# A change to a kernel

A Trainium2 kernel in raw Bass. Each change is traced through the code before it is run; then its result is given, and at the end why.

## The inputs

From the reference program:

~~~python
kernel_name = 'mk_recurrent_d1_jaxref_r8_b968c3'
_drawn_inputs = setup_inputs
def setup_inputs(seed: int=0):
    np.random.seed(seed)
    _w = jnp.asarray
    def _L0_attn_setup():
        import jax, jax.numpy as jnp
        import numpy as np
        H, P, N, DM = (32, 64, 64, 128)
        DI = H * P
        TH = H * (N // 2)
        DPROJ = 2 * DI + 2 * N + H + TH + H
        def _rms(x, w, eps=1e-05):
            return x * jax.lax.rsqrt(jnp.mean(x * x, -1, keepdims=True) + eps) * w
        key = jax.random.key(seed)
        ks = jax.random.split(key, 5)
        return {'u': jax.random.normal(ks[0], (2, 256, DM), jnp.float32), 'in_proj_w': jax.random.normal(ks[1], (DPROJ, DM), jnp.float32) * (1.0 / np.sqrt(DM)), 'dt_bias': jax.random.normal(ks[2], (H,), jnp.float32), 'A_log': jnp.log(jax.random.uniform(ks[3], (H,), jnp.float32, 1.0, 16.0)), 'D': jnp.ones((H,), jnp.float32), 'B_norm_w': jnp.ones((N,), jnp.float32), 'C_norm_w': jnp.ones((N,), jnp.float32), 'B_bias': jnp.ones((H, N), jnp.float32), 'C_bias': jnp.ones((H, N), jnp.float32), 'norm_w': jnp.ones((DI,), jnp.float32), 'out_proj_w': jax.random.normal(ks[4], (DM, DI), jnp.float32) * (1.0 / np.sqrt(DI))}
    _L0_attn_in = _L0_attn_setup()
    def _L0_ffn_setup():
        import jax, jax.numpy as jnp
        import numpy as np
        FP8_E4M3_MAX = 448.0
        def fake_quant_fp8(t):
            amax = jnp.max(jnp.abs(t))
            scale = FP8_E4M3_MAX / jnp.maximum(amax, 1e-12)
            q = (t * scale).astype(jnp.float8_e4m3fn).astype(jnp.float32)
            return q / scale
        key = jax.random.key(seed)
        k1, k2, k3 = jax.random.split(key, 3)
        d_in, d_out = (128, 128)
        x = jax.random.normal(k1, (4, 1024, d_in), dtype=jnp.float32)
        weight = jax.random.normal(k2, (d_out, d_in), dtype=jnp.float32) * (1.0 / np.sqrt(d_in))
        bias = jax.random.normal(k3, (d_out,), dtype=jnp.float32) * 0.01
        return {'x': x, 'weight': weight, 'bias': bias}
    _L0_ffn_in = _L0_ffn_setup()
    _d = {'L0_attn_u': _L0_attn_in['u'], 'L0_attn_in_proj_w': _L0_attn_in['in_proj_w'], 'L0_attn_dt_bias': _L0_attn_in['dt_bias'], 'L0_attn_A_log': _L0_attn_in['A_log'], 'L0_attn_D': _L0_attn_in['D'], 'L0_attn_B_norm_w': _L0_attn_in['B_norm_w'], 'L0_attn_C_norm_w': _L0_attn_in['C_norm_w'], 'L0_attn_B_bias': _L0_attn_in['B_bias'], 'L0_attn_C_bias': _L0_attn_in['C_bias'], 'L0_attn_norm_w': _L0_attn_in['norm_w'], 'L0_attn_out_proj_w': _L0_attn_in['out_proj_w'], 'L0_ffn_weight': _L0_ffn_in['weight'], 'L0_ffn_bias': _L0_ffn_in['bias']}
    _x0 = _d['L0_attn_u']
    _d['L0_attn_u'] = jax.random.normal(jax.random.fold_in(jax.random.key(seed), 1), (4, 1024, 128), dtype=_x0.dtype)
    del _x0
    return _d
def setup_inputs(seed=0):
    import zlib
    import numpy as np
    out = dict(_drawn_inputs(seed))
    spreads = {'L0_attn_D': (1.0, 0.6),
     'L0_attn_B_norm_w': (1.0, 0.6),
     'L0_attn_C_norm_w': (1.0, 0.6),
     'L0_attn_B_bias': (1.0, 0.6),
     'L0_attn_C_bias': (1.0, 0.6),
     'L0_attn_norm_w': (1.0, 0.2)}
    factors = {'L0_ffn_bias': 8.0}
    for name, (base, spread) in spreads.items():
        noise = np.random.default_rng([zlib.crc32(name.encode()), seed]).standard_normal(out[name].shape)
        drawn = base * np.exp(spread * noise) if base else spread * noise
        out[name] = jnp.asarray(drawn.astype(out[name].dtype))
    for name, factor in factors.items():
        out[name] = (out[name] * factor).astype(out[name].dtype)
    return out
~~~

## The kernel

This version passes the check below. Parts that the changes do not touch are left out, as marked.

~~~python
from contextlib import ExitStack
import concourse.bass as bass
from concourse import mybir
F32 = mybir.dt.float32
BF16 = mybir.dt.bfloat16
FP8 = mybir.dt.float8e4
ALU = mybir.AluOpType
ACT = mybir.ActivationFunctionType
AX = mybir.AxisListType
P = 128
H, HD, N, DM = 32, 64, 64, 128
DI = H * HD
BATCH, L = 4, 1024
TOK = BATCH * L
NC = TOK // P
CS = 4
ST = CS * P
NS = TOK // ST
NQ = H // 4
NP = H // 2
SPB = L // ST
EPS = 1e-5
# ... lines 23 to 27 left out
def bcast(ap, shape):
    return ap.to_broadcast(shape)
def prepare(nc, keep, dram, scratch):
    u, w_in, dt_bias, a_log, d_skip, b_norm, c_norm, b_bias, c_bias, norm_w, w_out, ffn_w, ffn_b = dram
    xn_d, tc_d, bc_d = scratch
    K = keep
    with ExitStack() as ctx:
        def sb(name, shape, dt=F32):
            return ctx.enter_context(nc.sbuf_tensor(name, shape, dt))
        def sem(name):
            return ctx.enter_context(nc.semaphore(name))
        ps = [ctx.enter_context(nc.psum_tensor(f"a_ps{i}", [P, 512], F32)) for i in range(7)]
        ps_bf = ctx.enter_context(nc.psum_tensor("a_psbf", [P, 4, P], BF16))
        big = sb("a_big", [P, NC * P])
        tmp = sb("a_tmp", [P, NC * P])
        xnT = sb("a_xnT", [P, TOK])
        tcT = sb("a_tcT", [P, TOK])
        ones = K["ones"]
        one_row = sb("a_one_row", [P, 1024])
        stage2 = sb("a_stage2", [P, 11 * P])
# ... lines 48 to 50 left out
        rowb = sb("a_rowb", [P, 3 * H + P + 2 * N])
# ... lines 52 to 54 left out
        mats = sb("a_mats", [P, 3, P])
        st32 = sb("a_st32", [P, 8, 2 * NC])
        cb1 = sb("a_cb1", [H, N])
# ... lines 58 to 69 stand in the diff
        w_v = sem("a_w_v")
        w_a = sem("a_w_a")
# ... lines 72 to 77 stand in the diff
        for_act = sem("a_for_act")
        a_m = sem("a_a_m")
        block = ctx.enter_context(nc.Block())
        zx_nat = tmp[:].rearrange("p (a m) -> p a m", a=NC)
        wo_nat = tcT[:, 0:DI]
        ident = K["ident"]
        @block.sync
        def _(sp):
            sp.dma_start(big[:].rearrange("p (c m) -> p c m", c=NC),
                         u.rearrange("b (c p) m -> p (b c) m", p=P)).then_inc(loaded[0], 16)
            sp.dma_start(zx_nat, w_in[0:2 * DI].rearrange("(a p) m -> p a m", p=P)).then_inc(loaded[1], 16)
            o = 2 * DI
            sp.dma_start(stage2[:, 0:P], w_in[o:o + P]).then_inc(loaded[2], 16)
            o += P
            sp.dma_start(stage2[0:H, 9 * P:10 * P], w_in[o:o + H]).then_inc(loaded[2], 16)
            sp.dma_start(stage2[:, P:9 * P].rearrange("p (a m) -> p a m", a=8),
                         w_in[o + H:o + H + 1024].rearrange("(a p) m -> p a m", p=P)).then_inc(loaded[2], 16)
            sp.dma_start(stage2[H:2 * H, 9 * P:10 * P], w_in[o + H + 1024:o + 2 * H + 1024]).then_inc(loaded[2], 16)
            sp.dma_start(stage2[:, 10 * P:11 * P], ffn_w).then_inc(loaded[2], 16)
            sp.dma_start(wo_nat, w_out).then_inc(loaded[3], 16)
            sp.dma_start(prm[0:16, :], norm_w.rearrange("(a p) -> a p", p=P)).then_inc(loaded[4], 16)
            for i, bias in enumerate((b_bias, c_bias)):
                r = 16 + 32 * i
                sp.dma_start(prm[r:r + 16, :], bias.rearrange("(q a) n -> q (a n)", a=2)).then_inc(loaded[4], 16)
                src = bias.rearrange("(q a) (f j) -> q a f j", a=2, f=2)
                dst = prm[r + 16:r + 32, :].rearrange("q (a f j) -> q a f j", a=2, f=2)
                for f in range(2):
# ... lines 105 to 110 stand in the diff
                at += n
            sp.wait_ge(v_m, 2)
            sp.dma_start(xn_d.rearrange("s p t -> p s t"), xnT[:].rearrange("p (s t) -> p s t", s=NS)).then_inc(stored, 16)
            sp.dma_start(tc_d.rearrange("s p t -> p s t"), tcT[:].rearrange("p (s t) -> p s t", s=NS)).then_inc(stored, 16)
            sp.wait_ge(v_m, 5)
            sp.dma_start(bc_d.rearrange("s p t -> p s t"), tmp[:].rearrange("p (s t) -> p s t", s=NS)).then_inc(stored, 16)
            sp.wait_ge(stored, 48)
        @block.gpsimd
        def _(pool):
            n = [0]
            def link(ins):
# ... lines 122 to 132 stand in the diff
            link(nc.gpsimd.memset(K["zeros_bf"][:], 0.0))
            link(nc.gpsimd.memset(mats[:], 0.0))
            link(nc.gpsimd.affine_select(out=mats[:, 0, :], in_=one_row[:, 0:P], compare_op=ALU.is_ge, fill=0.0, base=0,
# ... lines 136 to 149 left out
            link(nc.gpsimd.memset(K["cols"][:, 0:1], PI / 2))
            link(nc.gpsimd.memset(K["cols"][:, 1:2], MAGIC))
            link(nc.gpsimd.memset(K["goes_on"][:], 1.0))
# ... lines 153 to 159 stand in the diff
        groups.append([stage2[:, 0:P], stage2[0:2 * H, 9 * P:10 * P], stage2[:, 10 * P:11 * P], prm[0:80, :]])
        for g in range(2):
            groups.append([stage2[:, (1 + 4 * g + i) * P:(2 + 4 * g + i) * P] for i in range(4)])
        for g in range(4):
            groups.append([wo_nat[:, (4 * g + i) * P:(4 * g + i + 1) * P] for i in range(4)])
        groups.append([cbn[:, :]])
# ... lines 166 to 177 stand in the diff
                    pe.wait_ge(w_v if g % 2 == 0 else w_a, (g - 4) // 2 + 1)
                for i, src in enumerate(srcs):
# ... lines 180 to 185 stand in the diff
            pe.wait_ge(w_a, NG // 2)
            for g in range(8):
                if g >= 4:
                    pe.wait_ge(w_v if g % 2 == 0 else w_a, NG // 2 + (g - 4) // 2 + 1)
                for i in range(4):
# ... lines 191 to 203 stand in the diff
                        last = nc.tensor.matmul(ps[g % 4][:, i * P:i * P + P], xnT[:, c * P:c * P + P], wbc[:],
                                                start=True, stop=True)
                    else:
                        c = 8 * (g - 8) + i
                        last = nc.tensor.matmul(ps[g % 4][:, i * 64:i * 64 + 64], xnT[:, c * P:c * P + P], wdl[:],
# ... lines 209 to 222 stand in the diff
                last.then_inc(w_t, 1)
            pe.wait_ge(v_m, 5)
            for c in range(NC):
                last = nc.tensor.matmul(ps[c // 16][:, (c % 16) * H:(c % 16 + 1) * H], tmp[:, c * P:c * P + P], cbT[:],
                                        start=True, stop=True)
            last.then_inc(pe_m, 1)
            pe.wait_ge(v_m, 6)
# ... lines 230 to 232 left out
            last.then_inc(pe_m, 1)
            pe.wait_ge(v_m, 7)
# ... lines 235 to 238 left out
            last.then_inc(pe_m, 1)
            pe.wait_ge(v_m, 8)
            for g in range(8):
                if g >= 1:
                    pe.wait_ge(v_m, 8 + g)
                for i in range(4):
                    last = nc.tensor.transpose(ps_bf[0:3 * H, i, :], cum3[:, 4 * g + i, :], K["ident_bf"][:])
                last.then_inc(pe_m, 1)
# ... lines 247 to 257 left out
        def _(dve):
            n = [0]
            def link(ins):
                n[0] += 1
                ins.then_inc(dch, 1)
                dve.wait_ge(dch, n[0])
            def rsqrt_refined(r, v, t):
                link(nc.vector.tensor_tensor(t, r, r, ALU.mult))
                link(nc.vector.tensor_tensor(t, t, v, ALU.mult))
                link(nc.vector.tensor_scalar(t, t, -0.5, 1.5, ALU.mult, ALU.add))
                link(nc.vector.tensor_tensor(r, r, t, ALU.mult))
# ... lines 269 to 275 stand in the diff
                if g == 10:
                    nc.vector.tensor_scalar(K["w_th"][:, 512:1024], b[:], 0.15915494309189535, None, ALU.mult).then_inc(w_v, 1)
                elif g in (12, 14):
# ... lines 279 to 282 left out
                    dve.sem_inc(w_v, 1)
                else:
                    outs = weight_out(g, nc.vector.tensor_copy)
# ... lines 286 to 315 stand in the diff
                link(nc.vector.tensor_tensor_scan(tcT[:, b * L:(b + 1) * L], one_row[:], xnT[:, b * L:(b + 1) * L],
                                                  0.0, ALU.mult, ALU.add))
            dve.sem_inc(v_m, 1)
            link(nc.vector.tensor_copy(K["sel_pair"][:].rearrange("k (h d) -> k h d", d=64),
                                       bcast(K["sel"][:].unsqueeze(2), [3 * H, H, 64])))
# ... lines 321 to 348 stand in the diff
            dve.wait_ge(a_m, 2)
# ... lines 350 to 367 stand in the diff
            link(nc.vector.tensor_tensor(v3[0], dlv[:, :, 0:H], one_h(0), ALU.add))
            link(nc.vector.tensor_scalar(s[1][:], s[0][:], -1.0, None, ALU.mult))
            link(nc.vector.tensor_tensor(s[1][:], s[1][:], s[0][:], ALU.min))
            nc.vector.tensor_copy(v3[3], dlv[:, :, H:2 * H]).then_inc(for_act, 1)
            dve.wait_ge(a_m, 3)
# ... lines 373 to 401 stand in the diff
                link(nc.vector.tensor_tensor(K["dec"][:, a:b], ps[4 + i][:], s[0][:, a:b], ALU.subtract))
            dt3 = K["dtot"][:].rearrange("p (c r) -> p c r", r=NP)
            for i in range(2):
                for j in range(2):
                    q = slice(64 * j, 64 * j + 64)
                    link(nc.vector.tensor_copy(dt3[q, 16 * i:16 * i + 16, :],
                                               ps[4 + i][q, :].rearrange("p (c r j) -> p c r j", r=NP, j=2)[:, :, :, j]))
            c0 = s[0][:].rearrange("p (c h) -> p c h", h=H)
            for i in range(3):
                part = cum3[:, :, H * i:H * i + H]
                link(nc.vector.tensor_copy(part, c0))
# ... lines 413 to 419 stand in the diff
                link(nc.vector.tensor_tensor(s[3][:, a:b], s[3][:, a:b], ps[i][:], ALU.mult))
            cc3 = K["cc"][:].rearrange("p (c h) -> p c h", h=H)
# ... lines 422 to 428 stand in the diff
        def _(act):
            n = [0]
            def link(ins):
# ... lines 432 to 438 stand in the diff
                if g == 9:
                    nc.scalar.mul(K["w_th"][:, 0:512], b[:], 0.15915494309189535).then_inc(w_a, 1)
                elif g in (11, 13):
                    act.wait_ge(w_v, 5)
                    a0 = 4 * (g - 11)
                    for i in range(4):
                        link(nc.scalar.activation(K["w_o"][:, (a0 + i) * P:(a0 + i + 1) * P], b[:, i * P:i * P + P],
                                                  ACT.Copy, scale=K["prmT"][:, a0 + i:a0 + i + 1]))
# ... lines 447 to 472 stand in the diff
def units(nc, K, scratch):
    xn_d, tc_d, bc_d = scratch
    with ExitStack() as ctx:
        def sb(name, shape, dt=F32):
            return ctx.enter_context(nc.sbuf_tensor(name, shape, dt))
        def sem(name):
            return ctx.enter_context(nc.semaphore(name))
        def bank(name):
            return ctx.enter_context(nc.psum_tensor(name, [P, 512], F32))
# ... lines 482 to 489 left out
        xns = sb("xns", [P, ST])
# ... lines 491 to 510 left out
        tc_loaded, xn_loaded, bc_loaded, z_loaded = sem("tc_loaded"), sem("xn_loaded"), sem("bc_loaded"), sem("z_loaded")
        dup = [sem("dup0"), sem("dup1")]
        u_ready, bt_ready, x_ready, eb_ready = sem("u_ready"), sem("bt_ready"), sem("x_ready"), sem("eb_ready")
        st_ready, z_ready, out_ready, ssq_ready = sem("st_ready"), sem("z_ready"), sem("out_ready"), sem("ssq_ready")
        d_ready, s_ready, y_ready = sem("d_ready"), sem("s_ready"), sem("y_ready")
        e_ready, m_ready = sem("e_ready"), sem("m_ready")
        rounded, turned, absd = sem("rounded"), sem("turned"), sem("absd")
        sin_ready = sem("sin_ready")
        part_ready, rot_ready = sem("part_ready"), sem("rot_ready")
        ebs_ready, ce_ready = sem("ebs_ready"), sem("ce_ready")
        xk_ready, bw_ready = sem("xk_ready"), sem("bw_ready")
        th_ready, sz_ready, yt_ready, sq_ready = sem("th_ready"), sem("sz_ready"), sem("yt_ready"), sem("sq_ready")
# ... lines 523 to 528 stand in the diff
        T1, T2, T3, T4, T8 = NQ, 2 * NQ, 3 * NQ, 4 * NQ, 8 * NQ
        @block.sync
        def _(sp):
# ... lines 532 to 548 left out
            sp.dma_start(xns[:], xn_d[0]).then_inc(xn_loaded, 16)
# ... lines 550 to 574 left out
        def _(pe):
# ... lines 576 to 587 left out
                    last = nc.tensor.transpose(R[p][:, c * P:c * P + P], rot[:, q % 2, p, 0, c * P:c * P + P], K["ident"][:])
# ... lines 589 to 642 left out
            with pe.Fori(0, NS) as t:
                for q in range(NQ):
# ... lines 645 to 648 left out
                    pe.wait_ge(bw_ready, at(T2, t, 2 * q + 1))
                    angles(q + 2)
                    if q == 0:
                        pe.wait_ge(ssq_taken, at(1, t, 0))
                    exponents(t, q, t, 2)
                    scores(t, q, 2)
                    pe.wait_ge(bw_ready, at(T2, t, 2 * q + 2))
# ... lines 656 to 661 left out
                                                        start=True, stop=True)
                    last.then_inc(st_ready, 1)
# ... lines 664 to 669 stand in the diff
                    x_by_token((q + 1) % NQ, 0)
                    row_exponents(t, q, 1)
                    if q > 0:
                        project(t, q - 1, (0, 1))
                    pe.wait_ge(hch, at(9 * NQ, t, 9 * q + 9))
                    x_by_token((q + 1) % NQ, 1)
# ... lines 676 to 679 left out
                    for p in range(2):
                        pe.wait_ge(xk_ready, at(T2, t, 2 * q + 2 + p + 1))
                        w = K["w_zx"][:, (2 * q + p) * P:(2 * q + p + 1) * P]
                        nc.tensor.matmul(R[p][:], w, xnz[:], start=True, stop=True).then_inc(z_ready, 1)
                    for p in range(2):
                        pe.wait_ge(m_ready, at(T4, t, 4 * q + 2 * p + 2))
                        pe.wait_ge(ce_ready, at(T2, t, 2 * q + p + 1))
                        pe.wait_ge(yt_ready, at(T2, t, 2 * q - 1 + p))
                        for c in range(CS):
                            k = slice(c * P, c * P + P)
                            nc.tensor.matmul(Yp[p][:, k], xc[:, par, c, 128 * p:128 * p + 128], K["ident"][:],
                                             start=True, stop=False, is_transpose=True, skip_group_check=True)
# ... lines 692 to 701 left out
                    for p in range(2):
                        pe.wait_ge(sz_ready, at(T2, t, 2 * q + p + 1))
# ... lines 704 to 707 left out
                project(t, NQ - 1, range(CS))
                pe.wait_ge(sqa_ready, at(T2, t, T2))
                pe.wait_ge(e_ready, at(T4, t, T4 + 2))
                for c in range(CS):
                    last = nc.tensor.matmul(Dp[:, c:c + 1], sqa[:, c * P:c * P + P], K["ones"][:, 0:1],
                                            start=True, stop=True)
# ... lines 714 to 720 stand in the diff
                dve.wait_ge(sin_ready, at(T3, t, 3 * q))
                nc.vector.scalar_tensor_tensor(out=ang[:], in0=rnd[:], scalar=MAGIC, in1=R[0][:],
                                               op0=ALU.subtract, op1=ALU.subtract).then_inc(turned, 1)
            def x_scaled(t, q, tt, i):
                dve.wait_ge(x_ready, at(T2, t, 2 * q + i + 1))
                dve.wait_ge(y_ready, at(T2, t, 2 * q - 2))
                for dst, f in ((xk, "kk"), (xc, "cc")):
# ... lines 728 to 732 left out
                last.then_inc(xk_ready, 1)
            def rotation(t, q, p, w, f):
                pair = (q % NQ) * 2 + p
                col = K["prmT"][:, 16 * (1 + 2 * w + f) + pair:16 * (1 + 2 * w + f) + pair + 1]
                if w == 0 and f == 0:
                    dve.wait_ge(dup[p], t * (DUP * NQ) + DUP * (q + 1))
                    if q % NQ == 0 and p == 0:
                        dve.wait_ge(bc_loaded, (t + (q // NQ + 1)) * BC_LOADS)
# ... lines 741 to 769 left out
            with dve.Fori(0, NS) as t:
                def state(q, c):
                    dve.wait_ge(hch, at(9 * NQ, t, 9 * q + 1 + 2 * c))
                    for p in range(2):
                        dst = hs[:, c + 1, p, :] if c < CS - 1 else K["carry"][:, 2 * q + p, :]
# ... lines 775 to 777 left out
                for q in range(NQ):
# ... lines 779 to 801 left out
                    for p in range(2):
                        dve.wait_ge(th_ready, at(T2, t, 2 * q + p + 1))
                        nc.vector.scalar_tensor_tensor(out=th[:, p, :], in0=th[:, p, :], scalar=1.0, in1=R[p][:],
                                                       op0=ALU.add, op1=ALU.mult).then_inc(sz_ready, 1)
                    for p in range(2):
                        dve.wait_ge(sz_ready, at(T2, t, 2 * q + p + 1))
                        dve.wait_ge(y_ready, at(T2, t, 2 * q + p + 1))
                        dve.wait_ge(out_ready, at(T1, t, q))
# ... lines 810 to 815 stand in the diff
                nc.vector.tensor_copy(K["ssq"][:, bass.ds(t * CS, CS)], Dp[:, 0:CS]).then_inc(ssq_taken, 1)
                dve.wait_ge(out_ready, at(T1, t, T1))
                nc.vector.tensor_copy(K["s_acc"][:, bass.ds(t * ST, ST)], Op[:]).then_inc(acc_done, 1)
        @block.scalar
        def _(act):
            for s in (rounded, sin_ready, absd, e_ready, ebs_ready, th_ready, sq_ready):
                act.sem_inc(s, 1)
# ... lines 823 to 826 left out
            def sines(t, q, first=False):
                act.wait_ge(turned, at(T1, t, q + 1))
                nc.scalar.activation(rnd[:], ang[:], ACT.Abs).then_inc(absd, 1)
                if not first:
                    for p in range(2):
                        act.wait_ge(dup[p], t * (DUP * NQ) + DUP * q)
                nc.scalar.activation(tri[:, 0, :], ang[:], ACT.Sin, scale=TWO_PI).then_inc(sin_ready, 1)
                nc.scalar.activation(tri[:, 1, :], ang[:], ACT.Sin, scale=-TWO_PI).then_inc(sin_ready, 1)
                act.wait_ge(absd, at(T1, t, q + 1))
                act.wait_ge(part_ready, at(T8, t, 8 * q))
                nc.scalar.activation(tri[:, 2, :], rnd[:], ACT.Sin, scale=-TWO_PI, bias=K["cols"][:, 0:1]).then_inc(sin_ready, 1)
# ... lines 838 to 870 left out
        def _(pool):
# ... lines 872 to 887 left out
            with pool.Fori(0, NS) as t:
                pool.wait_ge(ssq_ready, at(1, t, 0))
                for q in range(NQ):
# ... lines 891 to 899 left out
                    for p in range(2):
                        pool.wait_ge(sq_ready, at(T2, t, 2 * q + p + 1))
                        pool.wait_ge(sqa_ready, at(T2, t, 2 * q + p))
                        nc.gpsimd.tensor_tensor(sqa[:], sqa[:], sq[:, p, :], ALU.add).then_inc(sqa_ready, 1)
def finish(nc, K, u, xn_d, out):
    with ExitStack() as ctx:
        def sb(name, shape, dt=F32):
            return ctx.enter_context(nc.sbuf_tensor(name, shape, dt))
        def sem(name):
            return ctx.enter_context(nc.semaphore(name))
        ps = [ctx.enter_context(nc.psum_tensor(f"f_ps{i}", [P, 512], F32)) for i in range(2)]
# ... lines 911 to 921 left out
        th = sb("f_th", [P, 2, ST])
        sr = sb("f_sr", [P, 2, ST])
# ... lines 924 to 929 stand in the diff
        scales_done = sem("f_scales")
        scaled = sem("f_scaled")
        xq_ready, g_ready, gate_done, th_done = sem("f_xq"), sem("f_g"), sem("f_gate_done"), sem("f_th_done")
        sr_done, prod_done, o_ready = sem("f_sr_done"), sem("f_prod_done"), sem("f_o_ready")
# ... lines 934 to 938 left out
        def _(sp):
# ... lines 940 to 942 left out
            for t in range(NS):
                if t >= AHEAD:
                    sp.wait_ge(o_ready, t - AHEAD + 1)
                sp.dma_start(xn[:, t % AHEAD, :], xn_d[t]).then_inc(loaded[t % AHEAD], 16)
                sp.dma_start(v4(xin[:, t % AHEAD, :]), u_v[t]).then_inc(loaded[t % AHEAD], 16)
                if t >= AHEAD - 1:
                    store(t - AHEAD + 1)
            for t in range(NS - AHEAD + 1, NS):
                store(t)
            for i in range(2):
# ... lines 953 to 958 stand in the diff
                    pe.wait_ge(gate_done, t - 1)
                for c in range(CS):
                    last = nc.tensor.matmul(ps[t % 2][:, c * P:c * P + P], xq[:, t % 2, c * P:c * P + P], wq[:], start=True, stop=True)
                last.then_inc(g_ready, 1)
        @block.scalar
        def _(act):
            act.wait_ge(for_act, 1)
            nc.scalar.activation(r[:, 1, :], r[:, 0, :], ACT.Sqrt).then_inc(root_done, 1)
            act.wait_ge(scales_done, 1)
            nc.scalar.activation(wv[:, 0, :], K["w_ffn"][:], ACT.Copy, scale=sc[:, 1:2]).then_inc(scaled, 1)
            nc.scalar.activation(wv[:, 1, :], K["w_ffn"][:], ACT.Abs, scale=sc[:, 1:2]).then_inc(scaled, 1)
            for t in range(NS + 1):
                if t < NS:
                    act.wait_ge(loaded[t % AHEAD], 32 * (t // AHEAD + 1))
                    if t >= 2:
                        act.wait_ge(xq_ready, t)
                    nc.scalar.activation(v[:, t % 2, :], xn[:, t % AHEAD, :], ACT.Copy, scale=sc[:, 0:1]).then_inc(scaled, 1)
                    nc.scalar.activation(mag[:, t % 2, :], xn[:, t % AHEAD, :], ACT.Abs, scale=sc[:, 0:1]).then_inc(scaled, 1)
                if t >= 1:
# ... lines 978 to 980 left out
                    nc.scalar.activation(th[:, (t - 1) % 2, :], gate[:, (t - 1) % 2, :], ACT.Tanh, scale=0.5).then_inc(th_done, 1)
        @block.vector
        def _(dve):
            n = [0]
            def link(ins):
                n[0] += 1
                ins.then_inc(chain, 1)
# ... lines 988 to 994 stand in the diff
            link(nc.vector.reciprocal(sc[:, 2:4], sc[:, 0:2]))
            link(nc.vector.tensor_tensor(sc[:, 4:5], sc[:, 2:3], sc[:, 3:4], ALU.mult))
            dve.wait_ge(root_done, 1)
            link(nc.vector.reciprocal(r[:, 2, :], r[:, 1, :]))
# ... lines 999 to 1003 left out
            dve.sem_inc(scales_done, 1)
            def quantise(dst, x, mg, m):
# ... lines 1006 to 1011 left out
                nc.vector.scalar_tensor_tensor(out=dst, in0=half[:, 0:m], scalar=2.0, in1=small[:, 0:m],
                                               op0=ALU.mult, op1=ALU.add).then_inc(xq_ready, 1)
# ... lines 1014 to 1041 left out
        def _(pool):
            pool.wait_ge(scales_done, 2)
            for t in range(NS + 1):
                if t < NS:
                    if t >= 2:
                        pool.wait_ge(o_ready, t - 1)
                    nc.gpsimd.tensor_tensor(v4(sr[:, t % 2, :]), v4(K["s_acc"][:, t * ST:(t + 1) * ST]),
                                            bcast(r[:, 2, t * CS:(t + 1) * CS].unsqueeze(2), [P, CS, P]), ALU.mult).then_inc(sr_done, 1)
                if t >= 1:
                    i = (t - 1) % 2
                    pool.wait_ge(prod_done, t)
                    pool.wait_ge(loaded[(t - 1) % AHEAD], 32 * ((t - 1) // AHEAD + 1))
                    if t >= 3:
                        pool.wait_ge(stored[i], 16 * ((t - 1) // 2))
                    nc.gpsimd.tensor_tensor(o[:, i, :], sr[:, i, :], xin[:, (t - 1) % AHEAD, :], ALU.add).then_inc(o_ready, 1)
def program(nc, dram, out):
    scratch = [nc.dram_tensor(n, [NS, P, ST], F32, kind="Internal").ap() for n in ("xn_t", "tc_t", "bc_t")]
# ... lines 1059 to 1065 stand in the diff
        prepare(nc, K, dram, scratch)
        units(nc, K, scratch)
        finish(nc, K, dram[0], scratch[0], out)
NAMES = ["u", "in_proj_w", "dt_bias", "A_log", "D", "B_norm_w", "C_norm_w", "B_bias", "C_bias", "norm_w", "out_proj_w"]
def kernel(**inputs):
# ... lines 1071 to 1075 left out
    for name in ["L0_attn_" + n for n in NAMES] + ["L0_ffn_weight", "L0_ffn_bias"]:
        a = np.ascontiguousarray(inputs[name])
        arrays["in_" + name] = a
        dram.append(nc.dram_tensor("in_" + name, a.shape, mybir.dt.from_np(a.dtype), kind="ExternalInput").ap())
# ... lines 1080 to 1082 left out
~~~

## The check

Each version is built for the chip and then run in the instruction-level simulator with its race detector on. The run must end, and the outputs must be finite and agree with the reference within bounds. A version can fail by a data race, a semaphore race, a deadlock, NaN or inf, wrong values, a read of memory that it has not written, or a refusal by the build. The simulator fills memory that was never written with NaN and refuses most reads of bytes that still belong to an earlier tile.

## Change 1, to the kernel above

~~~diff
--- before.py
+++ after.py
@@ -58,12 +58,12 @@
         cbs = sb("a_cbs", [H, 1])
         cbs2 = sb("a_cbs2", [H, P])
         cbb = sb("a_cbb", [P, H])
-        am = sb("a_am", [P, 2])
-        am2 = sb("a_am2", [2, 2])
+        wnc = sb("a_wnc", [P, 1])
         s = [sb(f"a_s{i}", [P, NC * H]) for i in range(4)]
         dl = sb("a_dl", [P, NC * 2 * H])
         cum3 = sb("a_cum3", [P, NC, 3 * H], BF16)
         loaded = [sem(f"a_loaded{i}") for i in range(5)]
+        ident_ready = sem("a_ident_ready")
         consts = sem("a_consts")
         xn_done = sem("a_xn_done")
         w_t = sem("a_w_t")
@@ -72,6 +72,7 @@
         stored = sem("a_stored")
         dch = sem("a_dch")
         ach = sem("a_ach")
+        centred, squared = sem("a_centred"), sem("a_squared")
         pch = sem("a_pch")
         pe_m = sem("a_pe_m")
         v_m = sem("a_v_m")
@@ -105,6 +106,8 @@
                     sp.dma_start(dst[:, :, f, :], src[:, :, 1 - f, :]).then_inc(loaded[4], 16)
             sp.dma_start(cbn[:, 0:N], c_bias).then_inc(loaded[4], 16)
             sp.dma_start(cbn[:, N:2 * N], b_bias).then_inc(loaded[4], 16)
+            for i, v in enumerate((b_norm, c_norm)):
+                sp.dma_start(wnc[N * i:N * i + N, :], v.rearrange("(n a) -> n a", a=1)).then_inc(loaded[4], 16)
             at = 0
             for v, n in ((dt_bias, H), (a_log, H), (d_skip, H), (ffn_b, P), (b_norm, N), (c_norm, N)):
                 sp.dma_start(row[0:1, at:at + n], v.rearrange("(a n) -> a n", a=1)).then_inc(loaded[4], 16)
@@ -122,11 +125,12 @@
                 n[0] += 1
                 ins.then_inc(pch, 1)
                 pool.wait_ge(pch, n[0])
-            link(nc.gpsimd.memset(ones[:], 1.0))
-            link(nc.gpsimd.memset(one_row[:], 1.0))
             link(nc.gpsimd.memset(ident[:], 0.0))
             link(nc.gpsimd.affine_select(out=ident[:], in_=ident[:], compare_op=ALU.not_equal, fill=1.0, base=0,
                                          pattern=[[-1, P]], channel_multiplier=1))
+            pool.sem_inc(ident_ready, 1)
+            link(nc.gpsimd.memset(ones[:], 1.0))
+            link(nc.gpsimd.memset(one_row[:], 1.0))
             link(nc.gpsimd.memset(K["ident_bf"][:], 0.0))
             link(nc.gpsimd.affine_select(out=K["ident_bf"][:], in_=K["ident_bf"][:], compare_op=ALU.not_equal, fill=1.0,
                                          base=0, pattern=[[-1, P]], channel_multiplier=1))
@@ -153,7 +157,7 @@
             for i in range(BATCH):
                 link(nc.gpsimd.memset(K["goes_on"][:, SPB * i:SPB * i + 1], 0.0))
             link(nc.gpsimd.memset(K["carry"][:], 0.0))
-            nc.gpsimd.memset(am2[:], 0.0).then_inc(consts, 1)
+            pool.sem_inc(consts, 1)
         groups = []
         for g in range(8):
             groups.append([zx_nat[:, 4 * g + i, :] for i in range(4)])
@@ -166,12 +170,12 @@
         NG = len(groups)
         @block.tensor
         def _(pe):
-            pe.wait_ge(consts, 1)
+            pe.wait_ge(ident_ready, 1)
             pe.wait_ge(loaded[1], 16)
             for g, srcs in enumerate(groups):
                 if g == 8:
                     pe.wait_ge(loaded[2], 80)
-                    pe.wait_ge(loaded[4], 16 * 15)
+                    pe.wait_ge(loaded[4], 16 * 17)
                 if g == 11:
                     pe.wait_ge(loaded[3], 16)
                 if g >= 4:
@@ -180,6 +184,7 @@
                     r = src.shape[0]
                     last = nc.tensor.transpose(ps[g % 4][:, i * P:i * P + r], src, ident[0:r, 0:r])
                 last.then_inc(w_t, 1)
+            pe.wait_ge(consts, 1)
             nc.tensor.matmul(ps[4][:, 0:row.shape[1]], one_row[0:1, 0:P], row[0:1, :], start=True, stop=True).then_inc(pe_m, 1)
             pe.wait_ge(xn_done, 1)
             pe.wait_ge(w_v, NG // 2)
@@ -191,13 +196,12 @@
                     c = 4 * g + i
                     last = nc.tensor.transpose(ps[g % 4][:, i * P:i * P + P], big[:, c * P:c * P + P], ident[:])
                 last.then_inc(w_t, 1)
-            pe.wait_ge(v_m, 1)
-            nc.tensor.transpose(ps[5][0:2, 0:P], am[:, 0:2], ident[:]).then_inc(pe_m, 1)
             pe.wait_ge(w_v, NG // 2 + 4)
             pe.wait_ge(w_a, NG // 2 + 4)
             for g in range(12):
                 if g >= 4:
-                    pe.wait_ge(w_v if g % 2 == 0 else w_a, NG // 2 + 4 + (g - 4) // 2 + 1)
+                    pe.wait_ge(w_v, NG // 2 + g + 1)
+                    pe.wait_ge(w_a, NG // 2 + g + 1)
                 for i in range(4 if g < 8 else 8):
                     if g < 8:
                         c = 4 * g + i
@@ -209,14 +213,13 @@
                                                 start=True, stop=True)
                 last.then_inc(w_t, 1)
             pe.wait_ge(v_m, 3)
-            nc.tensor.matmul(ps[6][:, 0:2], ones[0:2, 0:P], am2[0:2, 0:2], start=True, stop=True)
             nc.tensor.matmul(ps[6][:, 64:64 + H], cbs2[:, :], ident[0:H, 0:H], start=True, stop=True).then_inc(pe_m, 1)
             pe.wait_ge(v_m, 4)
-            pe.wait_ge(w_v, NG // 2 + 10)
-            pe.wait_ge(w_a, NG // 2 + 10)
+            pe.wait_ge(w_v, NG // 2 + 14)
+            pe.wait_ge(w_a, NG // 2 + 14)
             for g in range(8):
                 if g >= 4:
-                    pe.wait_ge(w_v if g % 2 == 0 else w_a, NG // 2 + 10 + (g - 4) // 2 + 1)
+                    pe.wait_ge(w_v if g % 2 == 0 else w_a, NG // 2 + 14 + (g - 4) // 2 + 1)
                 for i in range(4):
                     c = 4 * g + i
                     last = nc.tensor.transpose(ps[g % 4][:, i * P:i * P + P], big[:, c * P:c * P + P], ident[:])
@@ -269,7 +272,20 @@
             big3 = big[:].rearrange("p (c m) -> p c m", c=NC)
             tmp3 = tmp[:].rearrange("p (c m) -> p c m", c=NC)
             st = [st32[:, i, 0:NC] for i in range(8)]
-            dve.wait_ge(consts, 1)
+            dve.wait_ge(loaded[0], 16)
+            NB = L // P
+            for i in range(BATCH):
+                k = slice(NB * i, NB * i + NB)
+                link(nc.vector.tensor_reduce(st[0][:, k], big3[:, k], AX.X, ALU.add))
+                link(nc.vector.tensor_scalar(st[0][:, k], st[0][:, k], 1.0 / DM, None, ALU.mult))
+                nc.vector.tensor_tensor(big3[:, k], big3[:, k], bcast(st[0][:, k].unsqueeze(2), [P, NB, DM]),
+                                        ALU.subtract).then_inc(centred, 1)
+            xnT3 = xnT[:].rearrange("p (c m) -> p c m", c=NC)
+            for i in range(BATCH):
+                dve.wait_ge(squared, i + 1)
+                link(nc.vector.tensor_reduce(st[1][:, NB * i:NB * i + NB], xnT3[:, NB * i:NB * i + NB], AX.X, ALU.add))
+            link(nc.vector.tensor_scalar(st[1], st[1], 1.0 / DM, EPS, ALU.mult, ALU.add))
+            dve.sem_inc(for_act, 1)
             for g in range(0, NG, 2):
                 dve.wait_ge(w_t, g + 1)
                 b = ps[g % 4]
@@ -286,30 +302,18 @@
                     for o in outs[:-1]:
                         link(o)
                     outs[-1].then_inc(w_v, 1)
-            dve.wait_ge(w_v, NG // 2)
-            dve.wait_ge(loaded[0], 16)
-            link(nc.vector.tensor_reduce(st[0], big3, AX.X, ALU.add))
-            link(nc.vector.tensor_scalar(st[0], st[0], 1.0 / DM, None, ALU.mult))
-            dve.wait_ge(w_a, NG // 2)
-            link(nc.vector.tensor_tensor(big3, big3, bcast(st[0].unsqueeze(2), [P, NC, DM]), ALU.subtract))
-            link(nc.vector.tensor_tensor(tmp3, big3, big3, ALU.mult))
-            link(nc.vector.tensor_reduce(st[1], tmp3, AX.X, ALU.add))
-            link(nc.vector.tensor_scalar(st[1], st[1], 1.0 / DM, EPS, ALU.mult, ALU.add))
-            dve.sem_inc(for_act, 1)
             dve.wait_ge(a_m, 1)
             link(nc.vector.reciprocal(st[3], st[2]))
             rsqrt_refined(st[3], st[1], st[5])
             link(nc.vector.tensor_tensor(big3, big3, bcast(st[3].unsqueeze(2), [P, NC, DM]), ALU.mult))
             dve.sem_inc(xn_done, 1)
-            link(nc.vector.tensor_reduce(am[:, 0:1], big[:], AX.X, ALU.max))
-            link(nc.vector.tensor_reduce(st[6][:, 0:1], big[:], AX.X, ALU.min))
-            link(nc.vector.tensor_reduce(am[:, 1:2], stage2[:, 10 * P:11 * P], AX.X, ALU.max))
-            link(nc.vector.tensor_reduce(st[6][:, 1:2], stage2[:, 10 * P:11 * P], AX.X, ALU.min))
-            link(nc.vector.tensor_scalar(st[6][:, 0:2], st[6][:, 0:2], -1.0, None, ALU.mult))
-            nc.vector.tensor_tensor(am[:, 0:2], am[:, 0:2], st[6][:, 0:2], ALU.max).then_inc(v_m, 1)
+            link(nc.vector.tensor_reduce(K["mags"][:, 2 * NS:2 * NS + 1], stage2[:, 10 * P:11 * P], AX.X, ALU.max))
+            link(nc.vector.tensor_reduce(K["mags"][:, 2 * NS + 1:2 * NS + 2], stage2[:, 10 * P:11 * P], AX.X, ALU.min))
+            dve.sem_inc(v_m, 1)
             for g in range(0, 8, 2):
                 dve.wait_ge(w_t, NG + g + 1)
                 nc.vector.tensor_copy(xnT[:, 512 * g:512 * g + 512], ps[g % 4][:]).then_inc(w_v, 1)
+            dve.wait_ge(consts, 1)
             dve.wait_ge(w_a, NG // 2 + 4)
             dve.wait_ge(w_v, NG // 2 + 4)
             for b in range(BATCH):
@@ -321,28 +325,23 @@
             dve.wait_ge(pe_m, 1)
             link(nc.vector.tensor_copy(rowb[:], ps[4][:, 0:row.shape[1]]))
             link(nc.vector.tensor_copy(K["d_ffnb"][:], rowb[:, 3 * H:3 * H + P]))
-            dve.wait_ge(pe_m, 2)
-            link(nc.vector.tensor_reduce(st[6][0:2, 2:3], ps[5][0:2, 0:P], AX.X, ALU.max))
-            link(nc.vector.tensor_scalar(am2[0:2, 0:2], ident[0:2, 0:2], st[6][0:2, 2:3], None, ALU.mult))
             link(nc.vector.tensor_tensor(cb1[:], cbn[:, 0:N], cbn[:, N:2 * N], ALU.mult))
             link(nc.vector.tensor_reduce(cbs[:], cb1[:], AX.X, ALU.add))
             nc.vector.tensor_copy(cbs2[:], bcast(cbs[:], [H, P])).then_inc(v_m, 1)
             dlv = dl[:].rearrange("p (c k) -> p c k", k=64)
-            for g in range(0, 12, 2):
+            for g in range(12):
                 dve.wait_ge(w_t, NG + 8 + g + 1)
                 if g < 8:
                     nc.vector.tensor_copy(big[:, 512 * g:512 * g + 512], ps[g % 4][:]).then_inc(w_v, 1)
-                else:
+                elif g % 2 == 0:
                     nc.vector.tensor_copy(dl[:, 512 * (g - 8):512 * (g - 7)], ps[g % 4][:]).then_inc(w_v, 1)
-            dve.wait_ge(pe_m, 3)
-            link(nc.vector.tensor_copy(K["amax"][:], ps[6][:, 0:2]))
+            dve.wait_ge(pe_m, 2)
             link(nc.vector.tensor_copy(cbb[:], ps[6][:, 64:64 + H]))
-            dve.wait_ge(w_a, NG // 2 + 10)
-            dve.wait_ge(w_v, NG // 2 + 10)
+            dve.wait_ge(w_a, NG // 2 + 14)
+            dve.wait_ge(w_v, NG // 2 + 14)
             big64 = big[:].rearrange("p (g n) -> p g n", n=N)
             tmp64 = tmp[:].rearrange("p (g n) -> p g n", n=N)
             v64, r64, t64 = st32[:, 1, :], st32[:, 3, :], st32[:, 5, :]
-            link(nc.vector.tensor_tensor(tmp[:], big[:], big[:], ALU.mult))
             link(nc.vector.tensor_reduce(v64, tmp64, AX.X, ALU.add))
             link(nc.vector.tensor_scalar(v64, v64, 1.0 / N, EPS, ALU.mult, ALU.add))
             dve.sem_inc(for_act, 1)
@@ -350,18 +349,21 @@
             link(nc.vector.reciprocal(r64, st32[:, 2, :]))
             rsqrt_refined(r64, v64, t64)
             link(nc.vector.tensor_tensor(big64, big64, bcast(r64.unsqueeze(2), [P, 2 * NC, N]), ALU.mult))
-            wn = rowb[:, 3 * H + P:3 * H + 2 * P].unsqueeze(1)
-            link(nc.vector.tensor_tensor(big3, big3, bcast(wn, [P, NC, P]), ALU.mult))
+            dve.sem_inc(v_m, 1)
+            wbw = rowb[:, 3 * H + P:3 * H + P + N]
+            link(nc.vector.tensor_tensor(wbw, wbw, rowb[:, 3 * H + P + N:3 * H + 2 * P], ALU.mult))
             pr = tcT[:, 0:NC * N].rearrange("p (c n) -> p c n", n=N)
             dve.wait_ge(stored, 32)
             link(nc.vector.tensor_tensor(pr, big3[:, :, 0:N], big3[:, :, N:2 * N], ALU.mult))
-            link(nc.vector.tensor_reduce(st[0], pr, AX.X, ALU.add))
-            dve.sem_inc(v_m, 1)
             for g in range(0, 8, 2):
                 dve.wait_ge(w_t, NG + 20 + g + 1)
-                nc.vector.tensor_copy(tmp[:, 512 * g:512 * g + 512], ps[g % 4][:]).then_inc(w_v, 1)
-            dve.wait_ge(w_a, NG // 2 + 14)
-            dve.wait_ge(w_v, NG // 2 + 14)
+                nc.vector.tensor_scalar(tmp[:, 512 * g:512 * g + 512], ps[g % 4][:], wnc[:, 0:1], None, ALU.mult).then_inc(w_v, 1)
+                if g == 2:
+                    link(nc.vector.tensor_tensor(pr, pr, bcast(wbw.unsqueeze(1), [P, NC, N]), ALU.mult))
+                if g == 6:
+                    link(nc.vector.tensor_reduce(st[0], pr, AX.X, ALU.add))
+            dve.wait_ge(w_a, NG // 2 + 18)
+            dve.wait_ge(w_v, NG // 2 + 18)
             dve.sem_inc(v_m, 1)
             v3 = [x[:].rearrange("p (c h) -> p c h", h=H) for x in s]
             one_h = lambda a: bcast(rowb[:, a * H:(a + 1) * H].unsqueeze(1), [P, NC, H])
@@ -373,29 +375,29 @@
             link(nc.vector.tensor_scalar(s[2][:], s[1][:], 1.0, None, ALU.add))
             nc.vector.tensor_copy(K["kk"][:], s[2][:]).then_inc(for_act, 1)
             link(nc.vector.tensor_scalar(K["dec"][:], s[2][:], -1.0, None, ALU.add))
+            dve.sem_inc(for_act, 1)
             link(nc.vector.tensor_tensor(s[1][:], s[1][:], K["dec"][:], ALU.subtract))
-            link(nc.vector.reciprocal(K["dec"][:], s[2][:]))
-            link(nc.vector.tensor_tensor(s[1][:], s[1][:], K["dec"][:], ALU.mult))
             link(nc.vector.tensor_scalar(s[0][:], s[0][:], 0.0, None, ALU.max))
-            link(nc.vector.tensor_tensor(s[0][:], s[0][:], s[1][:], ALU.add))
-            dve.wait_ge(a_m, 4)
-            link(nc.vector.tensor_tensor(s[0][:], s[0][:], K["kk"][:], ALU.add))
             link(nc.vector.tensor_scalar(s[3][:], s[3][:], 1.0, None, ALU.add))
             link(nc.vector.reciprocal(s[3][:], s[3][:]))
+            dve.wait_ge(a_m, 4)
+            link(nc.vector.tensor_tensor(s[1][:], s[1][:], s[2][:], ALU.mult))
+            link(nc.vector.tensor_tensor(s[0][:], s[0][:], s[1][:], ALU.add))
+            link(nc.vector.tensor_tensor(s[0][:], s[0][:], K["kk"][:], ALU.add))
             link(nc.vector.tensor_tensor(K["kk"][:], s[3][:], s[0][:], ALU.mult))
             link(nc.vector.tensor_scalar(s[1][:], s[3][:], -1.0, 1.0, ALU.mult, ALU.add))
             link(nc.vector.tensor_tensor(s[1][:], s[1][:], s[0][:], ALU.mult))
             link(nc.vector.tensor_scalar(s[0][:], s[0][:], -1.0, None, ALU.mult))
             link(nc.vector.tensor_tensor(v3[2], v3[0], one_h(1), ALU.mult))
             dve.sem_inc(v_m, 1)
-            dve.wait_ge(pe_m, 4)
+            dve.wait_ge(pe_m, 3)
             for i in range(2):
                 o = v3[3][:, 16 * i:16 * i + 16, :]
                 link(nc.vector.tensor_tensor(o, ps[i][:].rearrange("p (c h) -> p c h", h=H),
                                              bcast(st[0][:, 16 * i:16 * i + 16].unsqueeze(2), [P, 16, H]), ALU.add))
             link(nc.vector.tensor_tensor(v3[3], v3[3], bcast(cbb[:].unsqueeze(1), [P, NC, H]), ALU.add))
             dve.sem_inc(v_m, 1)
-            dve.wait_ge(pe_m, 5)
+            dve.wait_ge(pe_m, 4)
             for i in range(2):
                 a, b = 512 * i, 512 * i + 512
                 link(nc.vector.tensor_copy(s[0][:, a:b], ps[2 + i][:]))
@@ -413,7 +415,7 @@
                 if i < 2:
                     link(nc.vector.tensor_tensor(c0, c0, part, ALU.subtract))
             dve.sem_inc(v_m, 1)
-            dve.wait_ge(pe_m, 6)
+            dve.wait_ge(pe_m, 5)
             for i in range(2):
                 a, b = 512 * i, 512 * i + 512
                 link(nc.vector.tensor_tensor(K["kk"][:, a:b], K["kk"][:, a:b], ps[i][:], ALU.add))
@@ -422,7 +424,7 @@
             link(nc.vector.tensor_scalar(s[3][:], s[3][:], -1.0, None, ALU.mult))
             link(nc.vector.tensor_tensor(cc3, v3[3], one_h(2), ALU.add))
             for g in range(8):
-                dve.wait_ge(pe_m, 7 + g)
+                dve.wait_ge(pe_m, 6 + g)
                 nc.vector.tensor_copy(K["cumT"][:, 512 * g:512 * g + 512],
                                       ps_bf[0:3 * H].rearrange("p c t -> p (c t)")).then_inc(v_m, 1)
         @block.scalar
@@ -432,7 +434,9 @@
                 n[0] += 1
                 ins.then_inc(ach, 1)
                 act.wait_ge(ach, n[0])
-            act.wait_ge(consts, 1)
+            for i in range(BATCH):
+                act.wait_ge(centred, i + 1)
+                nc.scalar.activation(xnT[:, i * L:(i + 1) * L], big[:, i * L:(i + 1) * L], ACT.Square).then_inc(squared, 1)
             for g in range(1, NG, 2):
                 act.wait_ge(w_t, g + 1)
                 b = ps[g % 4]
@@ -447,26 +451,31 @@
                     act.sem_inc(w_a, 1)
                 else:
                     weight_out(g, nc.scalar.copy)[0].then_inc(w_a, 1)
-            act.wait_ge(for_act, 1)
-            nc.scalar.activation(st32[:, 2, 0:NC], st32[:, 1, 0:NC], ACT.Sqrt).then_inc(a_m, 1)
+                if g == 1:
+                    act.wait_ge(for_act, 1)
+                    nc.scalar.activation(st32[:, 2, 0:NC], st32[:, 1, 0:NC], ACT.Sqrt).then_inc(a_m, 1)
             for g in range(1, 8, 2):
                 act.wait_ge(w_t, NG + g + 1)
                 nc.scalar.copy(xnT[:, 512 * g:512 * g + 512], ps[g % 4][:]).then_inc(w_a, 1)
-            for g in range(1, 12, 2):
+            for g in range(12):
                 act.wait_ge(w_t, NG + 8 + g + 1)
-                dst = big[:, 512 * g:512 * g + 512] if g < 8 else dl[:, 512 * (g - 8):512 * (g - 7)]
-                nc.scalar.copy(dst, ps[g % 4][:]).then_inc(w_a, 1)
+                if g < 8:
+                    nc.scalar.activation(tmp[:, 512 * g:512 * g + 512], ps[g % 4][:], ACT.Square).then_inc(w_a, 1)
+                elif g % 2 == 1:
+                    nc.scalar.copy(dl[:, 512 * (g - 8):512 * (g - 7)], ps[g % 4][:]).then_inc(w_a, 1)
             act.wait_ge(for_act, 2)
             nc.scalar.activation(st32[:, 2, :], st32[:, 1, :], ACT.Sqrt).then_inc(a_m, 1)
             for g in range(1, 8, 2):
                 act.wait_ge(w_t, NG + 20 + g + 1)
-                nc.scalar.copy(tmp[:, 512 * g:512 * g + 512], ps[g % 4][:]).then_inc(w_a, 1)
+                nc.scalar.activation(tmp[:, 512 * g:512 * g + 512], ps[g % 4][:], ACT.Copy, scale=wnc[:, 0:1]).then_inc(w_a, 1)
             act.wait_ge(for_act, 3)
             link(nc.scalar.activation(rowb[:, H:2 * H], rowb[:, H:2 * H], ACT.Exp))
             link(nc.scalar.activation(s[3][:], s[3][:], ACT.Exp, scale=-1.0))
             nc.scalar.activation(s[1][:], s[1][:], ACT.Exp).then_inc(a_m, 1)
             act.wait_ge(for_act, 4)
-            nc.scalar.activation(K["kk"][:], K["kk"][:], ACT.Ln).then_inc(a_m, 1)
+            link(nc.scalar.activation(K["kk"][:], K["kk"][:], ACT.Ln))
+            act.wait_ge(for_act, 5)
+            nc.scalar.activation(s[2][:], K["kk"][:], ACT.Exp, scale=-1.0).then_inc(a_m, 1)
             act.wait_ge(v_m, 8)
             link(nc.scalar.activation(K["dec"][:], K["dec"][:], ACT.Exp))
             link(nc.scalar.activation(K["dtot"][:], K["dtot"][:], ACT.Exp))
@@ -523,6 +532,7 @@
         sqa_ready = sem("sqa_ready")
         hch = sem("hch")
         acc_done, ssq_taken = sem("acc_done"), sem("ssq_taken")
+        mags_done = sem("mags_done")
         block = ctx.enter_context(nc.Block())
         def at(per, t, k):
             return t * per + max(k, 0) + 1
@@ -664,6 +674,8 @@
                     exponents(t, q, t, 3)
                     scores(t, q, 3)
                     row_exponents(t, q, 0)
+                    if q == NQ - 2:
+                        pe.wait_ge(mags_done, at(2, t, 2))
                     if q == NQ - 1:
                         pe.wait_ge(xn_loaded, (t + 2) * 16)
                     pe.wait_ge(turned, at(T1, t, q + 3))
@@ -714,7 +726,7 @@
                 last.then_inc(ssq_ready, 1)
         @block.vector
         def _(dve):
-            for s in (turned, bw_ready, m_ready, xk_ready, hch, part_ready, sz_ready, yt_ready, acc_done, ssq_taken):
+            for s in (turned, bw_ready, m_ready, xk_ready, hch, part_ready, sz_ready, yt_ready, acc_done, ssq_taken, mags_done):
                 dve.sem_inc(s, 1)
             def angles(t, q):
                 dve.wait_ge(rounded, at(T1, t, q + 1))
@@ -810,6 +822,10 @@
                         dve.wait_ge(sq_ready, at(T2, t, 2 * q))
                         nc.vector.tensor_tensor(yT[:, p, :], Yp[p][:], th[:, p, :], ALU.mult).then_inc(yt_ready, 1)
                     b_decayed(t, q + 1, tn)
+                    if q == 2:
+                        dve.wait_ge(xn_loaded, (t + 1) * 16)
+                        for i, op in enumerate((ALU.max, ALU.min)):
+                            nc.vector.tensor_reduce(K["mags"][:, bass.ds(t * 2 + i, 1)], xns[:], AX.X, op).then_inc(mags_done, 1)
                     scores(t, q + 1, 0)
                     scores(t, q + 1, 1)
                 dve.wait_ge(ssq_ready, at(1, t, 1))
@@ -924,6 +940,9 @@
         o = sb("f_o", [P, 2, ST])
         sc = sb("f_sc", [P, 6])
         r = sb("f_r", [P, 4, NC])
+        am = sb("f_am", [P, 2])
+        am2 = sb("f_am2", [2, 3])
+        am_ready, am_out = sem("f_am_ready"), sem("f_am_out")
         loaded = [sem(f"f_loaded{i}") for i in range(AHEAD)]
         stored = [sem("f_st0"), sem("f_st1")]
         chain, for_act, root_done = sem("f_chain"), sem("f_for_act"), sem("f_root_done")
@@ -953,6 +972,10 @@
                 sp.wait_ge(stored[i], 16 * (NS // 2))
         @block.tensor
         def _(pe):
+            pe.wait_ge(am_ready, 1)
+            nc.tensor.transpose(ps[0][0:2, 0:P], am[:], K["ident"][:]).then_inc(am_out, 1)
+            pe.wait_ge(am_ready, 2)
+            nc.tensor.matmul(ps[1][:, 0:2], K["ones"][0:2, 0:P], am2[:, 0:2], start=True, stop=True).then_inc(am_out, 1)
             for t in range(NS):
                 pe.wait_ge(xq_ready, t + 2)
                 if t >= 2:
@@ -988,7 +1011,18 @@
                 dve.wait_ge(chain, n[0])
             link(nc.vector.tensor_scalar(r[:, 0, :], K["ssq"][:], 0.25 / DI, EPS, ALU.mult, ALU.add))
             dve.sem_inc(for_act, 1)
-            link(nc.vector.tensor_scalar(sc[:, 0:2], K["amax"][:], 1e-12, None, ALU.max))
+            mx = K["mags"][:].rearrange("p (t i) -> p i t", i=2)
+            link(nc.vector.tensor_scalar(mx[:, 1, :], mx[:, 1, :], -1.0, None, ALU.mult))
+            link(nc.vector.tensor_tensor(mx[:, 0, :], mx[:, 0, :], mx[:, 1, :], ALU.max))
+            link(nc.vector.tensor_reduce(am[:, 0:1], mx[:, 0, 0:NS], AX.X, ALU.max))
+            link(nc.vector.tensor_copy(am[:, 1:2], mx[:, 0, NS:NS + 1]))
+            dve.sem_inc(am_ready, 1)
+            dve.wait_ge(am_out, 1)
+            link(nc.vector.tensor_reduce(am2[:, 2:3], ps[0][0:2, 0:P], AX.X, ALU.max))
+            link(nc.vector.tensor_scalar(am2[:, 0:2], K["ident"][0:2, 0:2], am2[:, 2:3], None, ALU.mult))
+            dve.sem_inc(am_ready, 1)
+            dve.wait_ge(am_out, 2)
+            link(nc.vector.tensor_scalar(sc[:, 0:2], ps[1][:, 0:2], 1e-12, None, ALU.max))
             link(nc.vector.reciprocal(sc[:, 0:2], sc[:, 0:2]))
             link(nc.vector.tensor_scalar(sc[:, 0:2], sc[:, 0:2], FP8_MAX, None, ALU.mult))
             dve.sem_inc(scales_done, 1)
@@ -1059,7 +1093,7 @@
     with ExitStack() as ctx:
         shapes = dict(ident=[P, P], ones=[P, P], w_zx=[P, 2 * DI], w_th=[P, H * 32], w_o=[P, DI], w_ffn=[P, P], prmT=[P, 80],
                       cols=[P, 2], goes_on=[P, NS], carry=[P, NP, HD], s_acc=[P, TOK], kk=[P, NC * H], cc=[P, NC * H],
-                      dec=[P, NC * H], dtot=[P, NC * NP], ssq=[P, NC], amax=[P, 2], d_ffnb=[P, P])
+                      dec=[P, NC * H], dtot=[P, NC * NP], ssq=[P, NC], mags=[P, 2 * NS + 2], d_ffnb=[P, P])
         K = {n: ctx.enter_context(nc.sbuf_tensor("k_" + n, s, F32)) for n, s in shapes.items()}
         for n, s in dict(ident_bf=[P, P], zeros_bf=[P, P], mask=[P, ST], sel=[3 * H, H], sel_pair=[3 * H, NP * P], nsel=[3 * H, H], cumT=[3 * H, TOK]).items():
             K[n] = ctx.enter_context(nc.sbuf_tensor("k_" + n, s, BF16))
~~~

### Trace

1. The hunks, in order.
- `am`, `am2` leave `prepare`. New: `wnc` [128,1] and the semaphores `ident_ready`, `centred`, `squared`.
- Two DMAs fill `wnc` on `loaded[4]`, and the PE wait goes from 16*15 to 16*17.
- Pool: `ident` is written first, then `ident_ready`. `consts` becomes a `sem_inc`.
- PE: starts on `ident_ready` and waits for `consts` later. The `am` transpose (`ps[5]`) and the `am2` matmul go. The 12-group loop waits on both `w_v` and `w_a`. Offsets go from +10 to +14.
- DVE: centring per batch moves to the top and reads squares from `xnT`. `mags` columns 16 and 17 are written. `consts` is waited later. The 12-group loop now copies every g<8 into `big`. `pe_m` counts drop by one. `wnc` and `wbw` scaling is added and the softplus is reordered.
- ACT: Square into `xnT`, Sqrt after g=1, Square of every g<8 of `ps[g % 4]` into `tmp`, `wnc` scale, new Exp on `for_act` 5.
- `units`: `mags_done`, two reduces of `xns` at q=2, a PE wait at q=6.
- `finish`: `am`, `am2`, `am_ready`, `am_out`, a transpose into `ps[0]` and a matmul into `ps[1]`.
- `program`: `amax` becomes `mags` [128,18].

2. `loaded[4]`. The printed DMAs are 1 (`norm_w`) + 2×3 (biases) + 2 (`cbn`) + 6 (`row`) = 15, and the two new ones make 17. The wait 16*17 = 272 is the full count. `wnc` takes partitions 0:64 and 64:128. It is read by DVE after `w_t` ≥ NG+21 and by ACT after `w_t` ≥ NG+22, both behind that PE wait.

3. Pool constants. `ident_ready` follows the link wait on the `affine_select`, and `consts` follows the link on the `carry` memset. PE reads `one_row` after `pe.wait_ge(consts, 1)`, and the DVE scan comes after the moved `dve.wait_ge(consts, 1)`. Whether `weight_out` touches a Pool-written tensor is in lines left out.

4. Can the new opening deadlock? NG = 8+1+2+4+1 = 16.
- DVE raises `centred` 1..4 needing only `loaded[0]`. ACT squares batch i after `centred` ≥ i+1. DVE reduces after `squared` ≥ i+1 and raises `for_act` to 1.
- ACT needs `w_t` ≥ 2 for g=1. PE groups 0..3 need only `ident_ready` and `loaded[1]`. Then Sqrt raises `a_m` to 1. There is no cycle.
- `xnT` is overwritten by the copies at `w_t` ≥ 17. These follow `xn_done`, which follows the linked reduces.
- The scaling of `big3` follows `squared` ≥ 4, so ACT's reads of `big` have ended.

5. Counts in the 12-group loop. Both `w_v` and `w_a` stand at 8+4 = 12 on entry. DVE increments for g=0..7, 8, 10, and ACT for g=0..7, 9, 11, so each ends at 22 = NG//2+14, as the new waits say.
- g=4 waits for 13 on both, which is group 0 drained from bank 0.
- g=8 waits for 17, group 4 drained.
- g=11 waits for 20, group 7 drained from bank 3.

PE's overwrites are ordered. ACT's writes into `tmp` follow PE's last read of `zx_nat` through `w_t`.

6. Who reads `ps[g % 4]` for g<8? Before the change DVE ran `range(0, 12, 2)` and ACT ran `range(1, 12, 2)`, so each bank had one reader. Now both run `range(12)`:
- DVE: `dve.wait_ge(w_t, NG + 8 + g + 1)`, then `tensor_copy(big[...], ps[g % 4][:])`.
- ACT: `act.wait_ge(w_t, NG + 8 + g + 1)`, then `activation(tmp[...], ps[g % 4][:], ACT.Square)`.

At g=0 both wait for `w_t` ≥ 25 and read bank `ps[0]`, all 128 partitions and 512 columns. At g=3 it is `w_t` ≥ 28 and `ps[3]`. At g=7 it is `w_t` ≥ 32 and `ps[3]`.

Does any wait order one reader behind the other? ACT has no wait on `w_v` or `v_m` in this loop or before it, so nothing puts ACT's read after DVE's.

DVE's last wait on ACT before the loop is `w_a` ≥ 12, the `xnT` copies. That count is reached before ACT's Square of group 0, which raises `w_a` to 13. Inside the loop DVE waits only on `w_t`. `w_t` ≥ 25+g implies ACT has finished group g−4, not group g. So nothing puts DVE's read after ACT's either.

DVE may arrive late at g=0, since it runs the scans first. That is timing, not an order, and from g=4 on both engines are released by the same increment.

The Trainium skill, "PSUM — Partial Sum Buffer", states that two engines on one bank and quadrant at once raise `PSUM_COLLISION`, a ScalarE read against a VectorE read included, and that colliding readers mostly get wrong data. This is an unordered pair on one bank, eight times over: a PSUM bank conflict.

7. `v_m` and `pe_m`.
- `v_m` is 1 after the `mags` reduces, 2 after the scans, 3 on `cbs2`, 4 after `big64` is scaled, 5 after `tmp` is filled. The numbering is unchanged.
- After `v_m` 4, PE and DVE both only read `big`.
- One `pe_m` increment was removed, and every later DVE wait drops by one (3→2, 4→3, 5→4, 6→5, 7+g→6+g).
- The third loop runs from 22 to 26 = NG//2+18.
- The overwrite of `tmp` follows the linked reduce of `tmp64`, through `v_m` 4 and `w_t`. It keeps one reader per bank.

8. Values. The transposed rows 0:64 are B and 64:128 are C, matching `wnc`. `wbw` = b_norm·c_norm multiplies `pr` before the reduce into `st[0]`.

In the softplus, `for_act` 5 follows the linked read of `s[2]` into `dec`, so ACT's write of exp(−ln s2) = 1/s2 into `s[2]` is ordered. DVE reads it after `a_m` ≥ 4. `for_act` 4 rides on the copy and 5 follows a later link, in that order.

9. `units`. `mags_done` starts at 1 and gains 2 per trip. `at(2, t, 2)` = 2t+3 gives 3 at t=0 and 17 at t=7, the count after trip t's reduces. `xn_loaded` ≥ (t+1)*16 orders the read after load t. Which PE signal releases the reload of `xns` is in lines left out. The columns written are 0..15, and 16 and 17 come from `prepare`.

10. `finish`.
- `mx` has shape [128,2,9], all of it written.
- The transpose into `ps[0]` follows `am_ready` 1. DVE reads it after `am_out` 1, and reads `ps[1]` after `am_out` 2.
- `am2[:, 0:2]` is written before `am_ready` 2.
- PE's first loop write waits on `xq_ready` ≥ 2, raised by DVE after those linked reads.
- All PSUM operands are on PE and DVE in fp32, which is legal.

11. Weighing. The counts agree, no cycle appears, the new names are written before they are read, and the arithmetic is equivalent. The one fault shown by printed lines is step 6: VectorE and ScalarE read the same PSUM bank with no semaphore between them, first `ps[0]` at `w_t` = 25 in `prepare`. That comes ahead of anything in `units` or `finish`. The missing order holds on every schedule. The forecast is a failure by PSUM bank conflict, reported as a race.

Verdict before the run: it fails with a data race (chance of passing: 12 in 100).

### Result

The version failed with a data race.

~~~text
PsumBankConflict: PSUM bank conflict (core 0): DVE READ(a_ps0) and the earlier Activation READ(a_ps0) both use PSUM bank 0, partitions 0-31, and nothing orders them: the earlier instruction is Activation instruction #24 and engine DVE is only synchronized with Activation instructions through #23.
Prior Instruction I-847 : ACT Activation wait:S[a_w_t]>=25 out=[dt.float32@a_tmp_set:[[4096, 128], [1, 512]]] in=[dt.float32@a_ps0_set:[[512, 128], [1, 512]], 0, 1, 0] func=ActivationFunctionType.Square  update:S[a_w_a]++1
Current Instruction I-622 : DVE TensorCopy wait:S[a_w_t]>=25 out=[dt.float32@a_big_set:[[4096, 128], [1, 512]]] in=[dt.float32@a_ps0_set:[[512, 128], [1, 512]]]  update:S[a_w_v]++1
~~~

## Trying a fix

Step 6 found this fault. The DVE `TensorCopy` and Activation #24, the `Square`, both wait only for `a_w_t` >= 25 and read `a_ps0`; DVE knows Activation through #23. A repair must order the two readers of each of the eight groups, or leave each group one reader.

~~~diff
--- before.py
+++ after.py
@@ -461,4 +461,5 @@
                 act.wait_ge(w_t, NG + 8 + g + 1)
                 if g < 8:
+                    act.wait_ge(w_v, NG // 2 + 4 + g + 1)
                     nc.scalar.activation(tmp[:, 512 * g:512 * g + 512], ps[g % 4][:], ACT.Square).then_inc(w_a, 1)
                 elif g % 2 == 1:
~~~

`w_v` is 12 at loop entry and 13 + g after DVE's copy of group g, so ACT squares only after that read. PE reuses the bank after both counts, which orders DVE's next read behind ACT. DVE waits for no square inside the loop, so no cycle appears. The counts stay unchanged. A later fault in `units` or `finish`, resting on left-out lines, is the main remaining risk. Chance of passing: 85 in 100.

The patched version passed the check.

The run confirms that one wait per group lets version 1 pass; the patched version was not run on a chip. The patch cures the fault: ACT's square of group g starts only after DVE's copy has completed. It gives up ACT's freedom to square a group before DVE copies it or while DVE copies it. The try says that DVE waits for no square inside the loop, which is true only of direct waits: from g = 4 on, DVE's copy of group g waits through `w_t` for the square of group g − 4. That chain only runs back to lower groups, so there is still no cycle. Squaring `big[:, 512 * g:512 * g + 512]` behind the same wait would be another place to mend, which no run tested.

## Why change 1 failed

The Trainium skill, "PSUM — Partial Sum Buffer", gives the rule: two engines must not use one bank and quadrant at once, and a read against a read counts. Before the change, the split into `range(0, 12, 2)` and `range(1, 12, 2)` gave each group one reader.

A chip would be harmed where the two reads overlap in time: colliding reads mostly return wrong data (not run on a chip).

The trace in hindsight. Step 6 decided it. One sentence of step 6 is false: it says that ACT has no wait on `w_v` in this loop or before it, but `act.wait_ge(w_v, 5)` stands in the earlier weight loop at g = 11 and 13. The conclusion holds, since 5 is below 13, the count left by DVE's copy of group 0. Steps 3 and 9 left open what stands in left-out lines (`weight_out`, the reload of `xns`). Step 10 assumed that DVE raises `xq_ready` to 2 after its linked reads, where the `quantise` calls are left out. The patched version adds one wait only, so those places pass the check; this settles nothing about the chip.

To carry over. When a change makes ScalarE and VectorE loop over the same PSUM banks instead of alternating, check that for each bank one reader is ordered after the other's completion, directly or through a third engine. A shared wait on the matmul's semaphore orders neither read against the other, and two reads of one bank and quadrant collide if they overlap.
